# A change to a kernel

A Trainium2 kernel in raw Bass. Each change is traced through the code before it is run; then its result is given, and at the end why.

## The kernel

This version passes the check below. Parts that the changes do not touch are left out, as marked.

~~~python
from contextlib import ExitStack
import concourse.bass as bass
from concourse import mybir
F32 = mybir.dt.float32
F16 = mybir.dt.float16
BF16 = mybir.dt.bfloat16
I16 = mybir.dt.int16
I32 = mybir.dt.int32
ALU = mybir.AluOpType
ACT = mybir.ActivationFunctionType
AX = mybir.AxisListType
P = 128
# ... lines 13 to 16 left out
class Link:
    def __init__(self, eng, sem):
        self.eng, self.sem, self.base, self.k = eng, sem, 0, 0
    def loop(self, i, per):
        self.start, self.per = self.base + self.k, per
        self.base = self.start + i * per
        self.k = 0
    def end_loop(self, n):
        assert self.k == self.per, (self.k, self.per)
        self.base, self.k = self.start + n * self.per, 0
    def __call__(self, ins, wait=True):
        ins.then_inc(self.sem, 1)
        self.k += 1
        if wait:
            self.eng.wait_ge(self.sem, self.base + self.k)
def build(nc, x, src, dst, typ, wf, wb, wloop, bf, bb, bself, w1, att_src, att_dst, b1, out):
    N, D = x.shape
    H, F_HEAD = att_src.shape
    R = wf.shape[0]
    E = src.shape[0]
    NB = -(-N // P)
    HALF = 8
# ... lines 39 to 44 stand in the diff
    TQ = T // 16
    IT2 = T // 16
    ARENA = 85120 // 4
    WREG = max(R * 2 * D, NB * D, 2 * T * H)
    SB = 7
    assert NB % SB == 0
    OB = 8
    OG = (NB - 1) // OB
    FULL = E // P
    REST = E - FULL * P
    with ExitStack() as ctx:
        def sb(name, shape, dt):
            return ctx.enter_context(nc.sbuf_tensor(name, shape, dt))
        def sem(name):
            return ctx.enter_context(nc.semaphore(name))
        bank = [ctx.enter_context(nc.psum_tensor(f"bank{i}", [P, 512], F32)) for i in range(8)]
        iota_row = sb("iota_row", [P, T], F16)
        iota_part = sb("iota_part", [P, 1], F32)
        ident16 = sb("ident16", [P, P], F16)
        ident32 = sb("ident32", [P, P], F32)
# ... lines 65 to 70 stand in the diff
            size = {F32: 4, I32: 4, F16: 2, BF16: 2}[dt]
            n = 1
            for d in shape:
                n *= d
            words = -(-n * size // 4)
            assert at % 4 == 0 and at // 4 + words <= ARENA, (at, words)
            v = arena[:, at // 4:at // 4 + words]
            if dt != F32:
                v = v.bitcast(dt)
            v = v[:, 0:n]
            if len(shape) == 2:
                v = v.rearrange("p (a b) -> p a b", b=shape[1])
            if len(shape) == 3:
                v = v.rearrange("p (a b c) -> p a b c", b=shape[1], c=shape[2])
            return v, at + 4 * words
        col, at = carve(0, [3, TG * P], I32)
        sort_at = at
# ... lines 88 to 95 stand in the diff
        oloc, at = carve(at, [STEP, P], F16)
        oblk, at = carve(at, [STEP, NB], F16)
        olocT16, at = carve(at, [STEP, P], F16)
        olocT32, at = carve(at, [STEP, P], F32)
        oblkT_all, at = carve(at, [STEP, P], F16)
        oblkT = oblkT_all[0:64]
# ... lines 102 to 113 stand in the diff
        ckb, at = carve(at, [T], F32)
        sort_end = at
        accf, at = carve(0, [NB * (D + H)], F32)
        rows, at = carve(at, [16, D + H], F32)
        acc0 = accf[:, 0:NB * D]
        oh, at = carve(at, [16, P], F32)
        ohT, at = carve(at, [16, P], F32)
        segmax, at1 = carve(0, [TQ * P], F32)
        locT, at1 = carve(at1, [TQ * P], F16)
# ... lines 123 to 127 left out
        wrel = wreg[:, 0:R * 2 * D].rearrange("p (r c o) -> p r c o", c=2, o=D)
# ... lines 129 to 134 left out
        sblk = [sb(f"sblk{s}", [P, T], I16) for s in range(2)]
        deg = [sb(f"deg{s}", [P, NB], F32) for s in range(2)]
        inv = [sb(f"inv{s}", [P, NB], F32) for s in range(2)]
# ... lines 138 to 144 left out
        minus1 = sb("minus1", [P, 1], F32)
        xin = sb("xin", [P, D], F32)
        xh = sb("xh", [P, D], F32)
        hT = sb("hT", [P, 2, P], F32)
        stage = sb("stage", [P, 2, 4 * D], F32)
# ... lines 150 to 173 left out
        hTd = scratch("hTd", (NB * P, 2 * P))
# ... lines 175 to 184 left out
        dv = sem("dv")
        a_oh = sem("a_oh")
        a_used = sem("a_used")
# ... lines 188 to 190 left out
        s_oh = sem("s_oh")
        s_tr = sem("s_tr")
        s_trcopied = sem("s_trcopied")
        s_c = sem("s_c")
        s_h = sem("s_h")
        s_g = sem("s_g")
        s_eq = sem("s_eq")
        s_rk = sem("s_rk")
        s_pos = sem("s_pos")
        p_oh = sem("p_oh")
# ... lines 201 to 206 left out
        w_in = sem("w_in")
        wb_in = sem("wb_in")
# ... lines 209 to 218 left out
        hT_in = sem("hT_in")
        loop_psum = sem("loop_psum")
        self_ready = sem("self_ready")
        self_out = sem("self_out")
# ... lines 223 to 229 stand in the diff
        oh_ready = sem("oh_ready")
        agg_done = sem("agg_done")
        acc_free = sem("acc_free")
# ... lines 233 to 270 left out
        pace = sem("pace")
# ... lines 272 to 274 left out
        w_all = sem("w_all")
# ... lines 276 to 280 left out
        gathered = [sem(f"gathered{u}") for u in range(16)]
        stage_sem = [[sem(f"table_out{s}_{j}") for j in range(2)] for s in range(2)]
# ... lines 283 to 289 left out
        def _(sp):
# ... lines 291 to 310 left out
            sp.dma_start(wrel, wf.rearrange("r (c i) o -> i r c o", i=P)).then_inc(w_in, 16)
            def table_rows(s, it):
                rows_of = table[s].rearrange("(n r) d -> n (r d)", r=R)
                for j in range(4):
                    sp.wait_ge(rel_copied, 8 * (s * NB + it) + 2 * (j + 1))
                    sp.dma_start(rows_of[bass.ds(it * P, P), j * 4 * D:(j + 1) * 4 * D], stage[:, j % 2, :]).then_inc(stage_sem[s][j % 2], 16)
            with sp.Fori(0, NB) as it:
                sp.wait_ge(xin_used, it + 1)
                sp.dma_start(xin[:, :], xpad[bass.ds(it * P, P), :]).then_inc(xin_in, 16)
                sp.wait_ge(hT_ready, it + 1)
                sp.dma_start(hTd[bass.ds(it * P, P), :], hT[:, :, :].rearrange("p c n -> p (c n)")).then_inc(hT_out, 16)
# ... lines 322 to 337 stand in the diff
                sp.wait_ge(n_grow, it + 1)
                sp.dma_start(gtab[bass.ds(it * P, P), :], grow[:, 0:D + H]).then_inc(n_out, 16)
                sp.dma_start(stab[bass.ds(it * P, P), :], grow[:, D:D + H]).then_inc(n_out, 16)
# ... lines 341 to 350 left out
        def _(pool):
            link = Link(pool, consts)
            pool.iota(iota_row[:, :], pattern=[[1, T]], base=0, channel_multiplier=0, allow_small_or_imprecise_dtypes=True).then_inc(consts, 1)
            pool.iota(iota_part[:, :], pattern=[[0, 1]], base=0, channel_multiplier=1, allow_small_or_imprecise_dtypes=True).then_inc(consts, 1)
            link.base = 2
            link(pool.memset(ident16[:, :], 0.0))
            link(pool.affine_select(out=ident16[:, :], in_=ident16[:, :], compare_op=ALU.not_equal, fill=1.0, base=0, pattern=[[-1, P]], channel_multiplier=1))
# ... lines 358 to 368 stand in the diff
                    for h in range(2):
                        half = 2 * (k * IT2 + it) + h
                        pool.wait_ge(free, half + 1)
                        pool.sem_inc(pace, 1)
                        pool.tensor_copy(idxst[:, h, :], idx[:, bass.ds(it * 16 + h * HALF, HALF)]).then_inc(idx_copied, 1)
                        pool.wait_ge(idx_copied, half + 1)
                        pool.sem_inc(pace, 1)
# ... lines 376 to 381 stand in the diff
                    pool.wait_ge(stage_sem[s][q], 16 * (2 * NB + 1))
                gather(s, table[s], lambda u: rows[:, u, 0:D], sidx[s], rows_free)
            pool.wait_ge(n_out, 32 * NB + 32)
            pool.wait_ge(idx_ready, 1)
# ... lines 386 to 392 stand in the diff
                act.wait_ge(col_psum, n + 1)
                nc.scalar.copy(col[:, n // TG, (n % TG) * P:(n % TG + 1) * P], bank[n % 2][:, 0:P]).then_inc(col_taken, 1)
            act.wait_ge(var_ready, 1)
            nc.scalar.activation(rstd[:, :], mv[:, :, 1], ACT.Sqrt, bias=eps[:, 0:1]).then_inc(std_ready, 1)
            act.wait_ge(consts, NCONST)
            act.sem_inc(hT_out, 16)
# ... lines 399 to 432 stand in the diff
            with act.Fori(0, NB) as it:
                act.wait_ge(n_T, it + 1)
                nc.scalar.activation(hT[:, :, :], bank[0][:, 0:2 * P].rearrange("p (c n) -> p c n", n=P), ACT.Relu).then_inc(n_hT, 1)
                act.wait_ge(n_out, 32 * (it + 1))
                act.sem_inc(pace, 1)
                act.wait_ge(n_psum, it + 1)
                nc.scalar.copy(grow[:, :], bank[1][:, 0:D + 2 * H]).then_inc(n_grow, 1)
            with act.Fori(0, IT2) as it:
                for h in range(2):
                    for u in range(h * HALF, (h + 1) * HALF):
                        act.wait_ge(gathered[u], 16 * (2 * IT2 + it + 1))
# ... lines 444 to 459 left out
            with act.Fori(0, IT2) as it:
# ... lines 461 to 466 left out
                for h in range(2):
                    for u in range(h * HALF, (h + 1) * HALF):
                        act.wait_ge(gathered[u], 16 * (3 * IT2 + it + 1))
                    act.sem_inc(pace, 1)
                    nc.scalar.copy(rows[:, h * HALF:(h + 1) * HALF, D:D + H], score[:, h * HALF:(h + 1) * HALF, :]).then_inc(weights_in, 1)
        @block.tensor
        def _(pe):
            pe.wait_ge(consts, NCONST)
            pe.wait_ge(nat_ready, 1)
            for n in range(NG):
                if n >= 2:
# ... lines 478 to 483 stand in the diff
                if s:
                    pe.wait_ge(p_taken, s)
                nc.tensor.matmul(bank[6][:, 0:NB], zero16[:, 0:P], zero16[:, 0:NB], start=True, stop=False)
# ... lines 487 to 493 stand in the diff
                nc.tensor.matmul(bank[6][:, 0:NB], zero16[:, 0:P], zero16[:, 0:NB], start=False, stop=True).then_inc(a_done, 1)
# ... lines 495 to 563 stand in the diff
                        mm.then_inc(p_used, 1)
                for c in range(2):
# ... lines 566 to 584 stand in the diff
                    mm = nc.tensor.transpose(bank[0][:, c * P:(c + 1) * P], xh[:, c * P:(c + 1) * P], ident32[:, :])
                mm.then_inc(n_T, 1)
                pe.wait_ge(n_hT, it + 1)
                pe.wait_ge(n_used, it + 1)
                for c in range(2):
                    mm = nc.tensor.matmul(bank[1][:, 0:D + 2 * H], hT[:, c, :], w1x[:, c, :], start=(c == 0), stop=(c == 1))
                mm.then_inc(n_psum, 1)
            pe.wait_ge(gm_T, 1)
            nc.tensor.transpose(bank[2][0:H, 0:P], gmd[:, :], ident32[:, :]).then_inc(gm_mm, 1)
# ... lines 594 to 596 left out
            with pe.Fori(0, TQ) as q:
                pe.wait_ge(f_stage, q + 1)
                for j in range(2):
                    mm = nc.tensor.transpose(bank[0][:, j * P:(j + 1) * P], stg[:, j, :], ident32[:, :])
# ... lines 601 to 604 left out
            with pe.Fori(0, IT2) as it:
                for h in range(2):
                    pe.wait_ge(oh_ready, 16 * (2 * IT2 + it) + HALF * (h + 1))
                    for u in range(HALF):
                        mm = nc.tensor.matmul(bank[2 + h][:, u * H:(u + 1) * H], oh[:, h * HALF + u, :],
# ... lines 610 to 612 left out
            with pe.Fori(0, IT2) as it:
                for q in range(4):
# ... lines 615 to 617 left out
                    for u in range(4):
                        mm = nc.tensor.transpose(bank[q % 2][:, u * P:(u + 1) * P], oh[:, 4 * q + u, :], ident32[:, :])
                    mm.then_inc(l_T, 1)
                pe.wait_ge(l_ohT, 4 * it + 4)
                for u in range(16):
                    if u % HALF == 0:
                        blks = load_blocks(mybir.EngineType.PE, 0, it * 16 + u)
                    blk = blks[u % HALF]
                    mm = nc.tensor.matmul(bank[2][:, u * 2 * H:(u + 1) * 2 * H], ohT[:, u, :],
                                          tab2[:, bass.ds(blk * 2 * H, 2 * H)], start=True, stop=True)
                mm.then_inc(l_look, 1)
                for h in range(2):
# ... lines 630 to 636 stand in the diff
        @block.vector
        def _(dve):
            V = nc.vector
            link = Link(dve, dv)
            V.memset(nat[:, 1:3, :, :], 0).then_inc(dv, 1)
            link.base = 1
# ... lines 643 to 665 left out
            dve.wait_ge(w_all, 16 * 8)
            for c in range(2):
                for j in range(2):
                    link(V.tensor_tensor(xh[:, :], w1x[:, c, 0:D], att_rows[:, j, :], ALU.mult))
                    link(V.tensor_reduce(w1x[:, c, D + j * H:D + (j + 1) * H], xh[:, :].rearrange("p (h f) -> p h f", h=H), AX.X, ALU.add))
            dve.sem_inc(xin_used, 1)
            dve.sem_inc(self_out, 16)
            dve.wait_ge(consts, NCONST)
# ... lines 674 to 708 stand in the diff
                dve.wait_ge(b_tot, 2 * (s + 1))
                link(V.tensor_scalar(toti[:, :], bank[7][:, 0:NB], 127.0, None, ALU.add))
                link(V.tensor_scalar(toti[:, :], toti[:, :], 7, None, ALU.arith_shift_right))
                link(V.tensor_copy(tot[:, :], toti[:, :]))
# ... lines 713 to 743 stand in the diff
                            dve.sem_inc(xin_used, 1)
                            dve.wait_ge(loop_psum, it + 1)
                            V.scalar_tensor_tensor(selfst[:, :], bank[7][:, 0:D], 2.0, selfst[:, :], ALU.mult, ALU.add).then_inc(self_ready, 1)
                link.end_loop(ITS)
# ... lines 748 to 774 stand in the diff
                link(V.tensor_scalar(inv[s][:, :], deg[s][:, :], 1.0, None, ALU.max))
# ... lines 776 to 782 stand in the diff
            def blocks_of(s, t):
                return load_blocks(mybir.EngineType.DVE, s, t)
            dve.wait_ge(acc_in, 16)
            for s in range(2):
                with dve.Fori(0, IT2) as it:
                    for h in range(2):
                        dve.wait_ge(rows_free, 2 * (s * IT2 + it) + h + 1)
                        dve.sem_inc(pace, 1)
                        blks = blocks_of(s, it * 16 + h * HALF)
                        one_hots_ready(s, it, h)
                        for u in range(h * HALF, (h + 1) * HALF):
                            blk = blks[u % HALF]
# ... lines 795 to 803 stand in the diff
                for s in range(2):
                    a = acc0[:, bass.ds(b * D, D)]
                    link(V.scalar_tensor_tensor(a, bias_rows[:, 1 + s, :], has[s][:, bass.ds(b, 1)], a, ALU.mult, ALU.add))
            link.end_loop(NB)
# ... lines 808 to 877 left out
            with dve.Fori(0, IT2) as it:
# ... lines 879 to 889 left out
                def message(u):
                    dve.wait_ge(gathered[u], 16 * (3 * IT2 + it + 1))
                    r = rows[:, u, 0:D].rearrange("p (h f) -> p h f", h=H)
                    V.tensor_tensor(r, r, score[:, u, :].unsqueeze(2).to_broadcast([P, H, F_HEAD]), ALU.mult).then_inc(msg_ready, 1)
                def add(u, blk):
# ... lines 895 to 901 stand in the diff
                    for u in range(h * HALF, (h + 1) * HALF):
                        message(u)
                        if u % HALF >= 2:
                            add(u - 2, blks[u % HALF - 2])
# ... lines 906 to 912 stand in the diff
            link(V.reciprocal(rden[:, :, :], rden[:, :, :]))
            dve.wait_ge(x1_in, 16)
            groups = [(g * OB, OB) for g in range(OG)] + [(NB - 1, 1)]
            for b0, n in groups:
                for b in range(b0, b0 + n):
                    r = af[:, b, 0:D].rearrange("p (h f) -> p h f", h=H)
                    link(V.tensor_tensor(r, r, rden[:, b, :].unsqueeze(2).to_broadcast([P, H, F_HEAD]), ALU.mult), wait=False)
                    link(V.tensor_tensor(x_all[:, b, :], x_all[:, b, :], bias_rows[:, 3, :], ALU.add))
# ... lines 921 to 938 left out
~~~

## The check

Each version is built for the chip and then run in the instruction-level simulator with its race detector on. The run must end, and the outputs must be finite and agree with the reference within bounds. A version can fail by a data race, a semaphore race, a deadlock, NaN or inf, wrong values, a read of memory that it has not written, or a refusal by the build. The simulator fills memory that was never written with NaN and refuses most reads of bytes that still belong to an earlier tile.

## Change 1, to the kernel above

~~~diff
--- before.py
+++ after.py
@@ -39,6 +39,8 @@
     STEP = 2 * HALF
     ET = -(-E // (P * STEP)) * STEP
     ITS = ET // STEP
+    EC = ET + STEP
+    STEPS = 2 * ITS + 2
     TG = -(-ET // P)
     T = -(-(E // P + NB) // 16) * 16
     TH = T // 2
@@ -65,6 +67,7 @@
         before16 = sb("before16", [P, P], F16)
         above32 = sb("above32", [P, P], F32)
         ones32 = sb("ones32", [P, P], F32)
+        ones16 = sb("ones16", [P, P], F16)
         zero16 = sb("zero16", [P, 512], F16)
         arena = sb("arena", [P, ARENA], F32)
         def carve(at, shape, dt):
@@ -88,8 +91,8 @@
         nat, at = carve(at, [3, TG, P], I32)
         natf, at = carve(at, [3, TG, P], F32)
         at = sort_at
-        keyloc, at = carve(at, [ET], F32)
-        keyblk, at = carve(at, [ET], F32)
+        keyloc, at = carve(at, [EC], F32)
+        keyblk, at = carve(at, [EC], F32)
         pay, at = carve(at, [3, ET], F32)
         tmpi, at = carve(at, [2, ET], I32)
         posf, at = carve(at, [ET], F32)
@@ -102,12 +105,13 @@
         hist, at = carve(at, [STEP, NB], F32)
         gsel, at = carve(at, [HALF, NB], F32)
         gs, at = carve(at, [HALF], F32)
-        rk, at = carve(at, [STEP], F32)
-        junk, at = carve(at, [P], F16)
+        equal, at = carve(at, [HALF, P], F16)
+        blkT, at = carve(at, [T], F16)
         cnt, at = carve(at, [NB], F32)
         tot, at = carve(at, [NB], F32)
         toti, at = carve(at, [NB], I32)
         tend, at = carve(at, [NB], F32)
+        tendT, at = carve(at, [1], F32)
         ohi, at = carve(at, [4, T], F16)
         olo, at = carve(at, [4, 3 * P], F16)
         olo = olo.rearrange("p a (k e) -> p a k e", e=P)
@@ -223,7 +227,13 @@
         self_stored = sem("self_stored")
         rel_psum = sem("rel_psum")
         rel_copied = sem("rel_copied")
-        node_mm_done = sem("node_mm_done")
+        tend_ready = sem("tend_ready")
+        tend_psum = sem("tend_psum")
+        tend_cmp = sem("tend_cmp")
+        blk_psum = sem("blk_psum")
+        blk_taken = sem("blk_taken")
+        s_wide = sem("s_wide")
+        s_rank = sem("s_rank")
         acc_in = sem("acc_in")
         idx_copied = sem("idx_copied")
         rows_free = sem("rows_free")
@@ -322,16 +332,16 @@
                 sp.wait_ge(self_ready, it + 1)
                 sp.dma_start(xself[bass.ds(it * P, P), :], selfst[:, :]).then_inc(self_out, 16)
                 table_rows(0, it)
-            sp.wait_ge(node_mm_done, NB)
+            sp.wait_ge(rel_psum, 8 * NB)
             sp.dma_start(wrel, wb.rearrange("r (c i) o -> i r c o", i=P)).then_inc(wb_in, 16)
             sp.wait_ge(hT_out, 16 * (NB + 1))
-            with sp.Fori(0, NB) as it:
-                sp.wait_ge(node_mm_done, NB + it)
-                sp.dma_start(hT[:, :, :].rearrange("p c n -> p (c n)"), hTd[bass.ds(it * P, P), :]).then_inc(hT_in, 16)
-                table_rows(1, it)
             sp.wait_ge(p_taken, 2)
             sp.wait_ge(self_out, 16 * (NB + 1))
             sp.dma_start(acc0.rearrange("p (b d) -> p b d", d=D), xself.rearrange("(b p) d -> p b d", p=P)).then_inc(acc_in, 16)
+            with sp.Fori(0, NB) as it:
+                sp.wait_ge(rel_psum, 8 * (NB + it))
+                sp.dma_start(hT[:, :, :].rearrange("p c n -> p (c n)"), hTd[bass.ds(it * P, P), :]).then_inc(hT_in, 16)
+                table_rows(1, it)
             sp.wait_ge(x1_ready, 1)
             sp.dma_start(x1d.rearrange("(b p) d -> p b d", p=P), acc0.rearrange("p (b d) -> p b d", d=D)).then_inc(x1_out, 16)
             with sp.Fori(0, NB) as it:
@@ -358,11 +368,12 @@
             link(pool.memset(ident32[:, :], 0.0))
             link(pool.affine_select(out=ident32[:, :], in_=ident32[:, :], compare_op=ALU.not_equal, fill=1.0, base=0, pattern=[[-1, P]], channel_multiplier=1))
             link(pool.memset(before16[:, :], 0.0))
-            link(pool.affine_select(out=before16[:, :], in_=before16[:, :], compare_op=ALU.is_gt, fill=-1.0, base=0, pattern=[[-1, P]], channel_multiplier=1))
+            link(pool.affine_select(out=before16[:, :], in_=before16[:, :], compare_op=ALU.is_gt, fill=-1.0, base=0, pattern=[[1, P]], channel_multiplier=-1))
             link(pool.memset(above32[:, :], 1.0))
             link(pool.affine_select(out=above32[:, :], in_=above32[:, :], compare_op=ALU.is_gt, fill=0.0, base=0, pattern=[[1, P]], channel_multiplier=-1))
             link(pool.memset(ones32[:, :], 1.0))
             link(pool.memset(zero16[:, :], 0.0))
+            link(pool.memset(ones16[:, :], 1.0))
             link(pool.memset(oblkT[:, :, :], 0.0))
             def gather(k, from_table, to, idx, free):
                 with pool.Fori(0, IT2) as it:
@@ -376,6 +387,16 @@
                         for u in range(HALF):
                             pool.indirect_dma_start(to(h * HALF + u), None, from_table,
                                                     bass.IndirectOffsetOnAxis(idxst[:, h, u:u + 1], 0)).then_inc(gathered[h * HALF + u], 16)
+            for s in range(2):
+                def widen(n, h):
+                    pool.wait_ge(s_trcopied, 2 * (s * (STEPS - 1) + n) + 1)
+                    pool.sem_inc(pace, 1)
+                    hs = slice(h * HALF, (h + 1) * HALF)
+                    pool.tensor_copy(olocT32[:, hs, :], olocT16[:, hs, :]).then_inc(s_wide, 1)
+                widen(0, 0)
+                with pool.Fori(0, ITS) as it:
+                    widen(2 * it + 1, 1)
+                    widen(2 * it + 2, 0)
             pool.wait_ge(p_taken, 2)
             for s in range(2):
                 for q in range(2):
@@ -386,7 +407,7 @@
             gather(2, stab, lambda u: ast[:, u, :], sidx[0], rows_free)
             pool.wait_ge(b_stage, TQ)
             gather(3, gtab, lambda u: rows[:, u, :], sidx[0], rows_free)
-        NCONST = 13
+        NCONST = 14
         @block.scalar
         def _(act):
             for n in range(NG):
@@ -399,34 +420,40 @@
             for s in range(2):
                 for q in range(2):
                     act.sem_inc(stage_sem[s][q], 16)
+            def relation_rows(s, it, groups, b0):
+                for g in groups:
+                    n = 8 * (s * NB + it) + g
+                    if g % 2 == 0:
+                        act.wait_ge(stage_sem[s][g // 2 % 2], 16 * (2 * it + g // 4 + 1))
+                        act.sem_inc(pace, 1)
+                    act.wait_ge(rel_psum, n + 1)
+                    nc.scalar.copy(stage[:, g // 2 % 2, (g % 2) * 2 * D:(g % 2 + 1) * 2 * D], bank[b0 + g % 2][:, :]).then_inc(rel_copied, 1)
             for s in range(2):
-                def relation_rows(it, groups):
-                    for g in groups:
-                        n = 8 * (s * NB + it) + g
-                        if g % 2 == 0:
-                            act.wait_ge(stage_sem[s][g // 2 % 2], 16 * (2 * it + g // 4 + 1))
-                            act.sem_inc(pace, 1)
-                        act.wait_ge(rel_psum, n + 1)
-                        nc.scalar.copy(stage[:, g // 2 % 2, (g % 2) * 2 * D:(g % 2 + 1) * 2 * D], bank[6 + g % 2][:, :]).then_inc(rel_copied, 1)
+                def turned(n, h):
+                    hs = slice(h * HALF, (h + 1) * HALF)
+                    act.wait_ge(s_tr, s * (STEPS - 1) + n + 1)
+                    nc.scalar.copy(olocT16[:, hs, :], bank[0][:, :].bitcast(F16).rearrange("p (t e) -> p t e", e=P)).then_inc(s_trcopied, 1)
+                    nc.scalar.copy(oblkT[0:NB, hs, :], bank[1][0:NB, :].bitcast(F16).rearrange("p (t e) -> p t e", e=P)).then_inc(s_trcopied, 1)
+                if s:
+                    act.wait_ge(s_wide, STEPS - 1)
+                turned(0, 0)
                 with act.Fori(0, ITS) as it:
                     for h in range(2):
-                        step = 2 * (s * ITS + it) + h
-                        hs = slice(h * HALF, (h + 1) * HALF)
-                        act.wait_ge(s_tr, step + 1)
-                        t16 = bank[0][:, :].bitcast(F16).rearrange("p (t e) -> p t e", e=P)
-                        nc.scalar.copy(olocT16[:, hs, :], t16).then_inc(s_trcopied, 1)
-                        nc.scalar.copy(olocT32[:, hs, :], t16).then_inc(s_trcopied, 1)
-                        nc.scalar.copy(oblkT[0:NB, hs, :], bank[1][0:NB, :].bitcast(F16).rearrange("p (t e) -> p t e", e=P)).then_inc(s_trcopied, 1)
+                        n = 2 * it + h + 1
+                        act.wait_ge(s_eq, s * 2 * ITS + n)
+                        act.wait_ge(s_rank, s * 2 * ITS + n)
+                        for c in range(2):
+                            nc.scalar.activation(equal[:, 4 * c:4 * c + 4, :], bank[4 + c][:, :].rearrange("p (t e) -> p t e", e=P), ACT.Relu,
+                                                 bias=minus1[:, 0:1]).then_inc(s_rk, 1)
+                        turned(n, (h + 1) % 2)
                         if h == 0 and s == 0:
                             act.wait_ge(hT_out, 16 * (it + 1))
                             act.wait_ge(xT_psum, it + 1)
                             nc.scalar.activation(hT[:, :, :], bank[6][:, 0:2 * P].rearrange("p (c n) -> p c n", n=P), ACT.Relu).then_inc(hT_ready, 1)
-                        act.wait_ge(s_eq, step + 1)
-                        for u in range(HALF):
-                            nc.scalar.activation(junk, bank[4 + u // 4][:, (u % 4) * P:(u % 4 + 1) * P], ACT.Relu, bias=minus1[:, 0:1],
-                                                 accum_out=rk[:, h * HALF + u:h * HALF + u + 1]).then_inc(s_rk, 1)
-                            act.wait_ge(s_rk, step * HALF + u + 1)
-                        relation_rows(it, range(4 * h, 4 * h + 4))
+                        if s == 0:
+                            relation_rows(0, it, range(4 * h, 4 * h + 4), 6)
+            with act.Fori(0, NB) as it:
+                relation_rows(1, it, range(8), 0)
             act.wait_ge(var_ready, 2)
             nc.scalar.activation(rstd[:, :], mv[:, :, 1], ACT.Sqrt, bias=eps[:, 0:1]).then_inc(std_ready, 1)
             act.sem_inc(n_out, 32)
@@ -478,6 +505,14 @@
                     pe.wait_ge(col_taken, n - 1)
                 nc.tensor.transpose(bank[n % 2][:, 0:P], natf[:, n // TG, n % TG, :], ident32[:, :]).then_inc(col_psum, 1)
             pe.wait_ge(col_taken, NG)
+            def relations(s, it, groups, b0):
+                for g in groups:
+                    n = 8 * (s * NB + it) + g
+                    if g > 1 or s == 1:
+                        pe.wait_ge(rel_copied, n - 1)
+                    for c in range(2):
+                        mm = nc.tensor.matmul(bank[b0 + g % 2][:, :], hT[:, c, :], wrel[:, 2 * g:2 * g + 2, c, :], start=(c == 0), stop=(c == 1))
+                    mm.then_inc(rel_psum, 1)
             pe.sem_inc(a_used, 2)
             pe.sem_inc(p_used, 4)
             for s in range(2):
@@ -487,7 +522,7 @@
                 with pe.Fori(0, ITS) as it:
                     for h in range(2):
                         step = 2 * (s * ITS + it) + h
-                        pe.wait_ge(a_oh, step + 1)
+                        pe.wait_ge(a_oh, (HALF + 1) * (step + 1))
                         for u in range(h * HALF, h * HALF + HALF):
                             mm = nc.tensor.matmul(bank[6][:, 0:NB], oloc[:, u, :], oblk[:, u, :], start=False, stop=False)
                         mm.then_inc(a_used, 1)
@@ -495,69 +530,75 @@
                 pe.wait_ge(b_cnt, s + 1)
                 nc.tensor.matmul(bank[7][:, 0:NB], ones32[:, :], cnt[:, :], start=True, stop=True).then_inc(b_tot, 1)
                 nc.tensor.matmul(bank[7][:, 64:64 + NB], above32[:, :], cnt[:, :], start=True, stop=True).then_inc(b_tot, 1)
-                pe.wait_ge(w_in if s == 0 else wb_in, 16)
-                pe.wait_ge(w_all, 16 * 8)
-                def relations(it, groups):
-                    for g in groups:
-                        n = 8 * (s * NB + it) + g
-                        if g > 1:
-                            pe.wait_ge(rel_copied, n - 1)
-                        for c in range(2):
-                            mm = nc.tensor.matmul(bank[6 + g % 2][:, :], hT[:, c, :], wrel[:, 2 * g:2 * g + 2, c, :], start=(c == 0), stop=(c == 1))
-                        mm.then_inc(rel_psum, 1)
+                pe.wait_ge(tend_ready, s + 1)
+                nc.tensor.transpose(bank[4][0:NB, 0:P], tend[:, :], ident32[:, :]).then_inc(tend_psum, 1)
+                pe.wait_ge(tend_cmp, s + 1)
+                for c in range(2):
+                    mm = nc.tensor.matmul(bank[4 + c][:, 0:TH], ones16[0:NB - 1, :], blkT[0:NB - 1, c * TH:(c + 1) * TH], start=True, stop=True)
+                mm.then_inc(blk_psum, 1)
+                pe.wait_ge(blk_taken, 2 * (s + 1))
+                def turn(n, h):
+                    pe.wait_ge(s_oh, (HALF + 1) * (s * STEPS + n + 1))
+                    t16 = bank[0][:, :].bitcast(F16).rearrange("p (t e) -> p t e", e=P)
+                    b16 = bank[1][:, :].bitcast(F16).rearrange("p (t e) -> p t e", e=P)
+                    for u in range(HALF):
+                        nc.tensor.transpose(t16[:, u, :], oloc[:, h * HALF + u, :], ident16[:, :])
+                        mm = nc.tensor.transpose(b16[0:NB, u, :], oblk[:, h * HALF + u, :], ident16[:, :])
+                    mm.then_inc(s_tr, 1)
+                    for u in range(HALF):
+                        mm = nc.tensor.matmul(bank[2][:, u * NB:(u + 1) * NB], oloc[:, h * HALF + u, :], oblk[:, h * HALF + u, :], start=True, stop=True)
+                    mm.then_inc(s_c, 1)
+                turn(0, 0)
+                if s == 0:
+                    pe.wait_ge(w_in, 16)
+                    pe.wait_ge(w_all, 16 * 8)
+                    pe.sem_inc(s_rank, 1)
                 with pe.Fori(0, ITS) as it:
                     for h in range(2):
-                        step = 2 * (s * ITS + it) + h
-                        us = range(h * HALF, h * HALF + HALF)
-                        pe.wait_ge(s_oh, step + 1)
-                        t16 = bank[0][:, :].bitcast(F16).rearrange("p (t e) -> p t e", e=P)
-                        b16 = bank[1][:, :].bitcast(F16).rearrange("p (t e) -> p t e", e=P)
-                        for u in us:
-                            nc.tensor.transpose(t16[:, u % HALF, :], oloc[:, u, :], ident16[:, :])
-                            mm = nc.tensor.transpose(b16[0:NB, u % HALF, :], oblk[:, u, :], ident16[:, :])
-                        mm.then_inc(s_tr, 1)
-                        for u in us:
-                            q = u % HALF
-                            mm = nc.tensor.matmul(bank[2][:, q * NB:(q + 1) * NB], oloc[:, u, :], oblk[:, u, :], start=True, stop=True)
-                        mm.then_inc(s_c, 1)
+                        n = 2 * it + h + 1
+                        pe.wait_ge(s_trcopied, 2 * (s * (STEPS - 1) + n))
+                        for u in range(HALF):
+                            o = bank[4 + u // 4][:, (u % 4) * P:(u % 4 + 1) * P]
+                            q = h * HALF + u
+                            nc.tensor.matmul(o, olocT16[:, q, :], olocT16[:, q, :], start=True, stop=False)
+                            nc.tensor.matmul(o, oblkT[:, q, :], oblkT[:, q, :], start=False, stop=False)
+                            mm = nc.tensor.matmul(o, ident16[:, :], before16[:, :], start=False, stop=True)
+                        mm.then_inc(s_eq, 1)
+                        pe.wait_ge(s_h, HALF * (s * (STEPS - 1) + n))
+                        turn(n, (h + 1) % 2)
                         if h == 0 and s == 0:
                             pe.wait_ge(xh_ready, it + 1)
                             for c in range(2):
                                 mm = nc.tensor.transpose(bank[6][:, c * P:(c + 1) * P], xh[:, c * P:(c + 1) * P], ident32[:, :])
                             mm.then_inc(xT_psum, 1)
-                        pe.wait_ge(s_trcopied, 3 * (step + 1))
-                        for u in us:
-                            q = u % HALF
-                            o = bank[4 + q // 4][:, (q % 4) * P:(q % 4 + 1) * P]
-                            nc.tensor.matmul(o, olocT16[:, u, :], olocT16[:, u, :], start=True, stop=False)
-                            nc.tensor.matmul(o, oblkT[:, u, :], oblkT[:, u, :], start=False, stop=False)
-                            mm = nc.tensor.matmul(o, ident16[:, :], before16[:, :], start=False, stop=True)
-                        mm.then_inc(s_eq, 1)
-                        pe.wait_ge(s_h, (step + 1) * HALF)
-                        for u in us:
-                            q = u % HALF
-                            mm = nc.tensor.matmul(bank[3][:, q * NB:(q + 1) * NB], olocT32[:, u, :], hist[:, u, :], start=True, stop=True)
+                        pe.wait_ge(s_wide, s * (STEPS - 1) + n)
+                        for u in range(HALF):
+                            q = h * HALF + u
+                            nc.tensor.matmul(bank[3][:, u * NB:(u + 1) * NB], olocT32[:, q, :], hist[:, q, :], start=True, stop=True)
+                        pe.wait_ge(s_rk, 2 * (s * 2 * ITS + n))
+                        for u in range(HALF):
+                            c = HALF * NB + u
+                            mm = nc.tensor.matmul(bank[3][:, c:c + 1], equal[:, u, :], ones16[:, 0:1], start=True, stop=True)
                         mm.then_inc(s_g, 1)
+                        pe.sem_inc(s_rank, 1)
                         if h == 0 and s == 0:
                             pe.wait_ge(hT_ready, it + 1)
                             for c in range(2):
                                 mm = nc.tensor.matmul(bank[7][:, 0:D], hT[:, c, :], wl[:, c, :], start=(c == 0), stop=(c == 1))
                             mm.then_inc(loop_psum, 1)
                             pe.wait_ge(self_ready, it + 1)
-                        if h == 0 and s == 1:
-                            pe.wait_ge(hT_in, 16 * (it + 1))
-                        relations(it, range(4 * h, 4 * h + 4))
-                        if h == 1:
-                            pe.wait_ge(rel_copied, 8 * (s * NB + it) + 8)
-                            pe.sem_inc(node_mm_done, 1)
-                        pe.wait_ge(s_rk, (step + 1) * HALF)
+                        if s == 0:
+                            relations(0, it, range(4 * h, 4 * h + 4), 6)
+                            if h == 1:
+                                pe.wait_ge(rel_copied, 8 * (it + 1))
                 pe.wait_ge(s_pos, s + 1)
+                pe.wait_ge(s_trcopied, 2 * (s + 1) * (STEPS - 1))
                 for c in range(2):
                     for k in range(3):
                         nc.tensor.matmul(bank[2 * k + c][:, 0:TH], zero16[:, 0:P], zero16[:, 0:TH], start=True, stop=False)
                 with pe.Fori(0, ET // 4) as it:
                     for u in range(4):
-                        pe.wait_ge(p_oh, 4 * (s * (ET // 4) + it) + u + 1)
+                        pe.wait_ge(p_oh, 4 * (4 * (s * (ET // 4) + it) + u + 1))
                         for k in range(3):
                             for c in range(2):
                                 mm = nc.tensor.matmul(bank[2 * k + c][:, 0:TH], olo[:, u, k, :], ohi[:, u, c * TH:(c + 1) * TH], start=False, stop=False)
@@ -566,19 +607,26 @@
                     for k in range(3):
                         mm = nc.tensor.matmul(bank[2 * k + c][:, 0:TH], zero16[:, 0:P], zero16[:, 0:TH], start=False, stop=True)
                 mm.then_inc(p_done, 1)
-            def sum_tiles(k):
-                with pe.Fori(0, IT2) as it:
-                    for h in range(2):
-                        half = 2 * (k * IT2 + it) + h
-                        for u in range(h * HALF, (h + 1) * HALF):
-                            pe.wait_ge(oh_ready, HALF * half + u % HALF + 1)
-                            pe.wait_ge(gathered[u], 16 * (k * IT2 + it + 1))
-                            pe.wait_ge(acc_free, 16 * (k * IT2 + it) + u + 1)
-                            nc.tensor.matmul(bank[u % 8][:, 0:D], oh[:, u, :], rows[:, u, 0:D], start=True, stop=True).then_inc(agg_done, 1)
-                        pe.wait_ge(agg_done, 16 * (k * IT2 + it) + (h + 1) * HALF)
-                        pe.sem_inc(rows_free, 1)
-            for k in range(2):
-                sum_tiles(k)
+            def sum_tiles(k, it, nodes):
+                for h in range(2):
+                    half = 2 * (k * IT2 + it) + h
+                    for u in range(h * HALF, (h + 1) * HALF):
+                        pe.wait_ge(oh_ready, HALF * half + u % HALF + 1)
+                        pe.wait_ge(gathered[u], 16 * (k * IT2 + it + 1))
+                        pe.wait_ge(acc_free, 16 * (k * IT2 + it) + u + 1)
+                        nc.tensor.matmul(bank[4 + u % 4][:, 0:D], oh[:, u, :], rows[:, u, 0:D], start=True, stop=True).then_inc(agg_done, 1)
+                        if nodes and u % 2:
+                            relations(1, it, [u // 2], 0)
+                    pe.wait_ge(agg_done, 16 * (k * IT2 + it) + (h + 1) * HALF)
+                    pe.sem_inc(rows_free, 1)
+            pe.wait_ge(wb_in, 16)
+            with pe.Fori(0, NB) as it:
+                pe.wait_ge(hT_in, 16 * (it + 1))
+                sum_tiles(0, it, True)
+            with pe.Fori(NB, IT2) as it:
+                sum_tiles(0, it, False)
+            with pe.Fori(0, IT2) as it:
+                sum_tiles(1, it, False)
             with pe.Fori(0, NB) as it:
                 pe.wait_ge(n_xh, it + 1)
                 for c in range(2):
@@ -630,7 +678,7 @@
                     for u in range(h * HALF, (h + 1) * HALF):
                         pe.wait_ge(msg_ready, 16 * it + u + 1)
                         pe.wait_ge(weights_in, 2 * it + h + 1)
-                        pe.wait_ge(acc_free, 16 * (2 * IT2 + it) + u + 1 - 4)
+                        pe.wait_ge(acc_free, 16 * (2 * IT2 + it) + u + 1)
                         nc.tensor.matmul(bank[4 + u % 4][:, 0:D + H], oh[:, u, :], rows[:, u, :], start=True, stop=True).then_inc(agg_done, 1)
                     pe.wait_ge(agg_done, 16 * (2 * IT2 + it) + (h + 1) * HALF)
                     pe.sem_inc(rows_free, 1)
@@ -674,35 +722,34 @@
             dve.wait_ge(col_taken, NG)
             for s in range(2):
                 key, other = (col[:, s, 0:ET], col[:, 1 - s, 0:ET])
+                link(V.memset(keyblk[:, ET:EC], -1.0), wait=False)
+                link(V.memset(keyloc[:, ET:EC], 0.0), wait=False)
                 ty = col[:, 2, 0:ET]
                 link(V.tensor_scalar(tmpi[:, 0, :], key, 7, None, ALU.arith_shift_right), wait=False)
                 link(V.tensor_scalar(tmpi[:, 1, :], key, 127, None, ALU.bitwise_and))
-                link(V.tensor_copy(keyblk[:, :], tmpi[:, 0, :]), wait=False)
-                link(V.tensor_copy(keyloc[:, :], tmpi[:, 1, :]))
+                link(V.tensor_copy(keyblk[:, 0:ET], tmpi[:, 0, :]), wait=False)
+                link(V.tensor_copy(keyloc[:, 0:ET], tmpi[:, 1, :]))
                 link(V.tensor_scalar(posf[:, :], key, 0.0, None, ALU.is_ge))
-                link(V.scalar_tensor_tensor(pay[:, 0, :], keyloc[:, :], 1.0, posf[:, :], ALU.add, ALU.mult))
+                link(V.scalar_tensor_tensor(pay[:, 0, :], keyloc[:, 0:ET], 1.0, posf[:, :], ALU.add, ALU.mult))
                 link(V.scalar_tensor_tensor(pay[:, 1, :], other, 16.0, ty, ALU.mult, ALU.add))
                 link(V.tensor_tensor(tmpi[:, 0, :], pay[:, 1, :], posf[:, :], ALU.mult))
                 link(V.tensor_scalar(tmpi[:, 1, :], tmpi[:, 0, :], 1023, None, ALU.bitwise_and))
                 link(V.tensor_copy(pay[:, 1, :], tmpi[:, 1, :]))
                 link(V.tensor_scalar(tmpi[:, 1, :], tmpi[:, 0, :], 10, None, ALU.arith_shift_right))
                 link(V.tensor_copy(pay[:, 2, :], tmpi[:, 1, :]))
-                def one_hots(it, h, per_link):
-                    q = h * HALF
-                    for u in range(q, q + HALF):
-                        V.tensor_scalar(oloc[:, u, :], iota_row[:, 0:P], keyloc[:, bass.ds(it * STEP + u, 1)], None, ALU.is_equal).then_inc(dv, 1)
-                        link.k += 1
-                    kb = keyblk[:, bass.ds(it * STEP + q, HALF)].unsqueeze(2).to_broadcast([P, HALF, NB])
+                def local_one_hots(t, h, done):
+                    for u in range(HALF):
+                        V.tensor_scalar(oloc[:, h * HALF + u, :], iota_row[:, 0:P], keyloc[:, bass.ds(t + u, 1)], None, ALU.is_equal).then_inc(done, 1)
+                def block_one_hots(t, h, done):
+                    kb = keyblk[:, bass.ds(t, HALF)].unsqueeze(2).to_broadcast([P, HALF, NB])
                     ib = iota_row[:, 0:NB].unsqueeze(1).to_broadcast([P, HALF, NB])
-                    return V.tensor_tensor(oblk[:, q:q + HALF, :], ib, kb, ALU.is_equal)
+                    V.tensor_tensor(oblk[:, h * HALF:(h + 1) * HALF, :], ib, kb, ALU.is_equal).then_inc(done, 1)
                 with dve.Fori(0, ITS) as it:
-                    link.loop(it, 2 * HALF + 2)
                     for h in range(2):
-                        step = 2 * (s * ITS + it) + h
-                        dve.wait_ge(a_used, step + 1)
-                        link(one_hots(it, h, None))
-                        dve.sem_inc(a_oh, 1)
-                link.end_loop(ITS)
+                        dve.wait_ge(a_used, 2 * (s * ITS + it) + h + 1)
+                        dve.sem_inc(pace, 1)
+                        local_one_hots(it * STEP + h * HALF, h, a_oh)
+                        block_one_hots(it * STEP + h * HALF, h, a_oh)
                 dve.wait_ge(a_done, s + 1)
                 link(V.tensor_copy(cnt[:, :], bank[6][:, 0:NB]))
                 V.tensor_copy(deg[s][:, :], cnt[:, :]).then_inc(b_cnt, 1)
@@ -713,31 +760,39 @@
                 link(V.tensor_tensor_scan(tend[:, :], tot[:, :], tot[:, :], 0.0, ALU.add, ALU.bypass))
                 link(V.tensor_tensor(tot[:, :], tend[:, :], tot[:, :], ALU.subtract))
                 link(V.scalar_tensor_tensor(hist[:, 0, :], tot[:, :], 128.0, bank[7][:, 64:64 + NB], ALU.mult, ALU.add))
-                link(V.memset(ckb[:, :], 0.0))
-                for b in range(NB - 1):
-                    link(V.scalar_tensor_tensor(ckb[:, :], iota_row[:, :], tend[:, b:b + 1], ckb[:, :], ALU.is_ge, ALU.add))
-                link(V.tensor_copy(sblk[s][:, :], ckb[:, :]))
-                PER = 2 * (HALF + 1 + 3) + (1 if s == 0 else 0)
+                dve.sem_inc(tend_ready, 1)
+                dve.wait_ge(tend_psum, s + 1)
+                link(V.tensor_copy(tendT[0:NB, :], bank[4][0:NB, 0:1]))
+                V.tensor_scalar(blkT[0:NB, :], iota_row[0:NB, :], tendT[0:NB, 0:1], None, ALU.is_ge).then_inc(tend_cmp, 1)
+                dve.wait_ge(blk_psum, s + 1)
+                for c in range(2):
+                    V.tensor_copy(sblk[s][:, c * TH:(c + 1) * TH], bank[4 + c][:, 0:TH]).then_inc(blk_taken, 1)
+                def count_on(n, h, first=False):
+                    for u in range(HALF):
+                        q = h * HALF + u
+                        if u or not first:
+                            dve.wait_ge(s_h, HALF * (s * (STEPS - 1) + n) + u)
+                        V.tensor_tensor(hist[:, (q + 1) % STEP, :], hist[:, q, :], bank[2][:, u * NB:(u + 1) * NB], ALU.add).then_inc(s_h, 1)
+                for n in range(2):
+                    local_one_hots(n * HALF, n, s_oh)
+                    block_one_hots(n * HALF, n, s_oh)
+                dve.wait_ge(s_c, s * (STEPS - 1) + 1)
+                count_on(0, 0, first=s == 0)
                 with dve.Fori(0, ITS) as it:
-                    link.loop(it, PER)
+                    link.loop(it, 2 * 3 + (1 if s == 0 else 0))
                     if s == 0:
                         dve.wait_ge(xin_in, 16 * (it + 1))
                         V.tensor_scalar(xh[:, :], xin[:, :], mv2[:, bass.ds(2 * it, 1)], rstd[:, bass.ds(it, 1)], ALU.subtract, ALU.mult).then_inc(xh_ready, 1)
                     for h in range(2):
-                        step = 2 * (s * ITS + it) + h
-                        q = h * HALF
-                        link(one_hots(it, h, None))
-                        dve.sem_inc(s_oh, 1)
-                        dve.wait_ge(s_c, step + 1)
-                        for u in range(HALF):
-                            n = q + u
-                            V.tensor_tensor(hist[:, (n + 1) % STEP, :], hist[:, n, :], bank[2][:, u * NB:(u + 1) * NB], ALU.add).then_inc(s_h, 1)
-                            dve.wait_ge(s_h, step * HALF + u + 1)
-                        dve.wait_ge(s_g, step + 1)
-                        link(V.tensor_tensor(gsel[:, :, :], bank[3][:, 0:HALF * NB].rearrange("p (t b) -> p t b", b=NB), oblk[:, q:q + HALF, :], ALU.mult))
+                        n = 2 * it + h + 1
+                        local_one_hots(it * STEP + (h + 2) * HALF, h, s_oh)
+                        dve.wait_ge(s_g, s * 2 * ITS + n)
+                        link(V.tensor_tensor(gsel[:, :, :], bank[3][:, 0:HALF * NB].rearrange("p (t b) -> p t b", b=NB), oblk[:, h * HALF:(h + 1) * HALF, :], ALU.mult))
+                        block_one_hots(it * STEP + (h + 2) * HALF, h, s_oh)
                         link(V.tensor_reduce(gs[:, :], gsel[:, :, :], AX.X, ALU.add))
-                        dve.wait_ge(s_rk, (step + 1) * HALF)
-                        link(V.tensor_tensor(posf[:, bass.ds(it * STEP + q, HALF)], gs[:, :], rk[:, q:q + HALF], ALU.add))
+                        link(V.tensor_tensor(posf[:, bass.ds(it * STEP + h * HALF, HALF)], gs[:, :], bank[3][:, HALF * NB:HALF * (NB + 1)], ALU.add))
+                        dve.wait_ge(s_c, s * (STEPS - 1) + n + 1)
+                        count_on(n, (h + 1) % 2)
                         if h == 0 and s == 0:
                             dve.wait_ge(self_out, 16 * (it + 1))
                             link(V.tensor_tensor(selfst[:, :], xin[:, :], bias_rows[:, 0, :], ALU.add))
@@ -748,27 +803,25 @@
                 link(V.tensor_copy(tmpi[:, 0, :], posf[:, :]))
                 link(V.tensor_scalar(tmpi[:, 1, :], tmpi[:, 0, :], 7, None, ALU.arith_shift_right), wait=False)
                 link(V.tensor_copy(posf[:, :], tmpi[:, 0, :]))
-                link(V.tensor_copy(keyblk[:, :], tmpi[:, 1, :]), wait=False)
+                link(V.tensor_copy(keyblk[:, 0:ET], tmpi[:, 1, :]), wait=False)
                 link(V.tensor_scalar(tmpi[:, 0, :], tmpi[:, 0, :], 127, None, ALU.bitwise_and))
-                link(V.tensor_copy(keyloc[:, :], tmpi[:, 0, :]))
+                link(V.tensor_copy(keyloc[:, 0:ET], tmpi[:, 0, :]))
                 dve.sem_inc(s_pos, 1)
                 with dve.Fori(0, ET // 4) as it:
                     for u in range(4):
                         dve.wait_ge(p_used, 4 * (s * (ET // 4) + it) + u + 1)
                         t = bass.ds(it * 4 + u, 1)
-                        V.tensor_scalar(ohi[:, u, :], iota_row[:, :], keyblk[:, t], None, ALU.is_equal).then_inc(dv, 1)
+                        dve.sem_inc(pace, 1)
+                        V.tensor_scalar(ohi[:, u, :], iota_row[:, :], keyblk[:, t], None, ALU.is_equal).then_inc(p_oh, 1)
                         for k in range(3):
-                            V.tensor_scalar(olo[:, u, k, :], iota_row[:, 0:P], keyloc[:, t], pay[:, k, t], ALU.is_equal, ALU.mult).then_inc(dv, 1)
-                        n = 16 * it + 4 * u + 4
-                        dve.wait_ge(dv, link.base + link.k + n)
-                        dve.sem_inc(p_oh, 1)
-                link.base += 4 * ET
+                            V.tensor_scalar(olo[:, u, k, :], iota_row[:, 0:P], keyloc[:, t], pay[:, k, t], ALU.is_equal, ALU.mult).then_inc(p_oh, 1)
                 dve.wait_ge(p_done, s + 1)
                 for c in range(2):
                     cs = slice(c * TH, (c + 1) * TH)
                     link(V.tensor_scalar(sloc[s][:, cs], bank[c][:, 0:TH], -1.0, None, ALU.add))
                     link(V.tensor_copy(ckb[:, cs], bank[2 + c][:, 0:TH]))
                     link(V.scalar_tensor_tensor(sidx[s][:, cs], bank[4 + c][:, 0:TH], 1024.0, ckb[:, cs], ALU.mult, ALU.add))
+                dve.wait_ge(s_wide, (s + 1) * (STEPS - 1))
                 dve.sem_inc(p_taken, 1)
             for s in range(2):
                 link(V.tensor_scalar(has[s][:, :], deg[s][:, :], 0.0, None, ALU.is_gt), wait=False)
@@ -776,7 +829,7 @@
                 link(V.reciprocal(inv[s][:, :], inv[s][:, :]))
                 link(V.tensor_tensor(inv[s][:, :], inv[s][:, :], has[s][:, :], ALU.mult))
             dve.sem_inc(rows_free, 2)
-            dve.sem_inc(acc_free, 8)
+            dve.sem_inc(acc_free, 4)
             def one_hots_ready(s, it, h):
                 for u in range(h * HALF, (h + 1) * HALF):
                     V.tensor_scalar(oh[:, u, :], iota_row[:, 0:P], sloc[s][:, bass.ds(it * 16 + u, 1)], None, ALU.is_equal).then_inc(oh_ready, 1)
@@ -795,9 +848,9 @@
                             a = acc0[:, bass.ds(blk * D, D)]
                             tg = 16 * (s * IT2 + it) + u
                             dve.wait_ge(agg_done, tg + 1)
-                            dve.wait_ge(acc_free, 8 + tg)
-                            V.scalar_tensor_tensor(a, bank[u % 8][:, 0:D], inv[s][:, bass.ds(blk, 1)], a, ALU.mult, ALU.add).then_inc(acc_free, 1)
-            dve.wait_ge(acc_free, 8 + 2 * T)
+                            dve.wait_ge(acc_free, 4 + tg)
+                            V.scalar_tensor_tensor(a, bank[4 + u % 4][:, 0:D], inv[s][:, bass.ds(blk, 1)], a, ALU.mult, ALU.add).then_inc(acc_free, 1)
+            dve.wait_ge(acc_free, 4 + 2 * T)
             acc3 = acc0.rearrange("p (b d) -> p b d", d=D)
             with dve.Fori(0, NB) as b:
                 link.loop(b, 2)
@@ -895,7 +948,7 @@
                     a = accf[:, bass.ds(blk * (D + H), D + H)]
                     tg = 16 * (2 * IT2 + it) + u
                     dve.wait_ge(agg_done, tg + 1)
-                    dve.wait_ge(acc_free, 8 + tg)
+                    dve.wait_ge(acc_free, 4 + tg)
                     V.tensor_tensor(a, a, bank[4 + u % 4][:, 0:D + H], ALU.add).then_inc(acc_free, 1)
                 for h in range(2):
                     blks = blocks_of(0, it * 16 + h * HALF)
@@ -906,7 +959,7 @@
                     add(u - 1, blks[HALF - 2])
                     add(u, blks[HALF - 1])
             link.end_loop(IT2)
-            dve.wait_ge(acc_free, 8 + 3 * T)
+            dve.wait_ge(acc_free, 4 + 3 * T)
             dve.sem_inc(fin_start, 1)
             af = accf.rearrange("p (b d) -> p b d", d=D + H)
             link(V.tensor_scalar(rden[:, :, :], af[:, :, D:D + H], TINY, None, ALU.max))
~~~

### Trace

1. The hunks in order.
- Constants: `EC = ET + STEP`, `STEPS = 2 * ITS + 2`, a new `ones16`.
- Arena: `keyloc` and `keyblk` grow to EC. `rk` and `junk` give way to `equal`, `blkT` and `tendT`.
- Semaphores: seven are added and `node_mm_done` goes.
- SP: `acc_in` moves before the second hT/table loop, which now waits on `rel_psum`.
- Pool: `before16` is flipped, `ones16` is set, and `widen` fills `olocT32`.
- ACT: `equal` replaces the accumulated rank, the transposes run a tile ahead, and relation 1 moves after the sorts, on banks 0/1.
- PE: `turn` pipeline, block numbers through banks 4/5, rank in bank 3, relation 1 inside `sum_tiles`, sums in banks 4..7.
- DVE: one-hots count directly on `a_oh`, `s_oh`, `p_oh`; `count_on`; `acc_free` starts at 4.

2. Constants. Two iotas, four memset/select pairs (ident16, ident32, before16, above32), then ones32, zero16, ones16 and oblkT give 2+8+4 = 14 = NCONST. It closes.

3. Does the arena still fit? N and E are not printed. The pipeline needs ITS = NB, and SB = 7 must divide NB. With NB = 49, ET = 784, T = 848, TG = 7, the bytes are:
- col 10752, two keys 6400, pay 9408, tmpi 6272, posf 3136: 35968.
- oloc 4096, oblk 1568, olocT16 4096, olocT32 8192, oblkT 4096: 58016.
- hist 3136, gsel 1568, gs 32, equal 2048, blkT 1696, four NB arrays 784, tendT 4: 67284.
- ohi 6784, olo 3072, ckb 3392: 80532, under 85120.

nat/natf end at 10752+21504 = 32256, below oblkT, so Pool's early memset of oblkT touches nothing live. `ones16` costs 256 bytes.

4. Is the rank still right? `before16[p,j]` keeps 0 where j-p > 0 and is -1 elsewhere. `equal[p,j]` = relu(matches + before - 1) is 1 only for two matches and j > p. The matmul with lhsT = equal sums over p, giving for m the number of equal p < m. That is the old rank. Column `HALF * NB + u` reaches 399 < 512, inside bank 3.

5. Block numbers. `tend` is transposed to bank 4 after `tend_ready`, which follows a waited link. DVE copies column 0, waits, and writes `blkT[0:NB]`. PE sums NB-1 rows with ones16, the old count. PE rewrites bank 4 only after `tend_cmp` and again only after `blk_taken` 2(s+1). TH = 424 fits a bank. The sblk writes reach DVE's later reads through blk_taken, PE, then `s_c`.

6. Tile counts. DVE makes 2 + 2*ITS = STEPS tiles, 9 increments each. PE turns 1 + 2*ITS = STEPS-1. PE waits 9*(s*STEPS+n+1), while s_c, s_tr and s_wide use STEPS-1 and s_h uses 8*(STEPS-1). The last one-hot starts at ET-16+24 = ET+8 and ends at EC, inside the memset tail. First trip n=1: PE needs s_trcopied 2, s_h 8, s_oh 18, all made by the prologue. Last trip n=2*ITS: s_oh 9*(2ITS+1), made one trip earlier.

7. Can DVE overwrite one-hots under PE? At n it writes tile n+1 into half h, last read by turn(n-1, h). DVE already waited `s_c` >= n before count_on(n-1), and the transposes precede those matmuls in PE order. oblk[h] is rewritten after gsel's waited link. It closes.

8. hist and bank 2. PE reads hist of half h after s_h 8n. count_on(n) writes the other half's entries 1..7 and entry h*8, after `s_g` n. PE rewrites bank 2 in turn(n) after s_h 8n. Bank 3 is rewritten after that same wait, and count_on(n-1) follows the posf link of trip n-1. It closes.

9. `pe.sem_inc(s_rank, 1)` follows matmuls that PE has not waited for. Can ACT overwrite `equal` while PE reads it? The Trainium skill's PSUM page warns that a sequencer increment is not completion. But ACT also waits `s_eq` n, attached to matmuls issued after the rank matmuls of n-1, and that page says matmuls start and complete in program order. s_eq alone therefore orders the write. Counts: one initial, one per trip; s=1, n=1 needs 2ITS+1, exactly what exists.

10. olocT16 and olocT32. Pool's widen(m) waits the odd count, the olocT16 copy of tile m; ACT's increments come in order. Its target half was read for tile m-2 in trip m-1, before turn(m), whose s_tr gates ACT. ACT overwriting olocT16 of tile m-2 follows turn(m), and PE in trip m-1 waited s_wide for m-1 tiles, which includes tile m-2. Across s, ACT waits s_wide STEPS-1. The last widen is waited for before p_taken.

11. Banks 0, 1, 4, 5, 6, 7. turn(n) follows s_trcopied 2n. The eq matmuls of n+1 follow s_rk 2n. Bank 6 holds xT, then relation g=0 after hT_ready. Bank 7 holds the loop product, then g=1 after self_ready. `rel_copied` 8(it+1) guards the next trip and the s=1 counting. The bank-2 reads of the last count_on precede s_pos; its own s_h is not waited, but later DVE links are, and the Trainium skill states VectorE's queue is strict FIFO.

12. Could the moved relations deadlock? SP loads wb at rel_psum 8NB, acc after p_taken 2, then hT at rel_psum 8(NB+it). PE waits wb_in, hT_in, then gathered; the first gather needs only table 0. Groups u//2 for odd u are 0..7 per trip. n = 8NB needs rel_copied 8NB-1, present. ACT's stage wait opens on its initial 16, and the next needs SP's table rows. DVE needs acc_in, no longer behind that loop. Gather 1 waits for all of stage_sem[1], produced during sum 0. With IT2 = 53 > 49, `Fori(NB, IT2)` is legal. No cycle appears.

13. Is stage still being read by table 0's DMA when relation 1 writes it? The first relation 1 matmul follows `gathered[0]` and `gathered[1]`, issued after Pool waited for stage_sem[0] in full. It closes. Bank 0 is reused for n_T after sum 1, whose gathers need all the relation copies.

14. acc_free. Matmul tg waits tg+1 with 4 initial, so add tg-4 is done: four banks, four slots. The message phase lags its adds by two, and its bounds 4+tg and 4+3T agree. p_oh: 4 per edge column, waits 4*(4*(...)+u+1); the removed `link.base += 4 * ET` matches increments taken off dv. DVE's link makes 6 (+1 for s=0) increments per trip, equal to `per`.

15. Uses of node_mm_done, rk or acc_free in the omitted parts cannot be read. In the printed lines every removed name is gone. The riskiest access is ACT's rewrite of `equal` behind a bare sequencer increment; `act.wait_ge(s_eq, s * 2 * ITS + n)` closes it through PE order. No fault was found, so the forecast is a pass.

Verdict before the run: it passes the check (chance of passing: 80 in 100).

### Result

The version passed the check.

## Why change 1 passed

A near version failed with a data race:

~~~text
RaceCondition: Single-core race (core 0)
WRITE(arena) without proper synchronization with prior op READ(arena) which is Pool instruction #217, but this WRITE is only synchronized with Pool instructions through #216. The current op is SDMA packets on HWDGE queue of SP (qSPDynamicHW) engines 0,1,2,3,4,5,6,7,8,9,10,11,12,13,14,15 (#365 on engine 0).
Prior Instruction I-323 :  PL TensorCopy out=[dt.float32@arena_set+11432:[[21280, 128], [1, 1024]]] in=[dt.float16@arena_set+20816:[[42560, 128], [1, 1024]]]  update:S[s_wide]++1
[cut]
~~~

From that version to this one:

~~~diff
--- before.py
+++ after.py
@@ -822,4 +822,5 @@
                     link(V.tensor_copy(ckb[:, cs], bank[2 + c][:, 0:TH]))
                     link(V.scalar_tensor_tensor(sidx[s][:, cs], bank[4 + c][:, 0:TH], 1024.0, ckb[:, cs], ALU.mult, ALU.add))
+                dve.wait_ge(s_wide, (s + 1) * (STEPS - 1))
                 dve.sem_inc(p_taken, 1)
             for s in range(2):
~~~

The weak point is the last `widen(2 * it + 2, 0)` of the second sort. It is the widen of tile 2*ITS, and nothing on PE waits for it: the last `pe.wait_ge(s_wide, s * (STEPS - 1) + n)` has n = 2*ITS, one short of the STEPS-1 = 2*ITS+1 widens per sort. Before this line, `p_taken` could therefore reach 2 with that Pool copy still running. SP then issues the DMA into `acc0`, which starts at arena byte 0 and, with NB = 49 and D = 256, ends at byte 50176.

The near version's message shows this pair. Instruction I-323, Pool TensorCopy with `update:S[s_wide]++1`, reads float16 offset 20816, byte 41632: `olocT16`, half 0. It writes float32 offset 11432, byte 45728: `olocT32`, half 0. Both lie under `acc0`. SP's DMA was synchronized only through Pool #216, one before #217. That it is the `acc0` load is likely; the message does not name the source line.

`dve.wait_ge(s_wide, (s + 1) * (STEPS - 1))` before `dve.sem_inc(p_taken, 1)` makes `p_taken` cover the last copy. The rule, from the message and code: whoever reuses an arena region must be ordered after every engine's last access to it.

The trace in hindsight. The forecast was right. Step 10 decided it: "The last widen is waited for before p_taken" is the near version's missing line, though it does not name the `acc0` DMA that needs it. Step 15 ranked the `equal` rewrite as riskiest; its closing by `s_eq` holds. Recounted: 14 constants, the 80532-byte sum, 9*(2ITS+1) for `s_oh`, 2ITS+1 for `s_rank`, 6 or 7 links per trip. The message's offsets 41632 and 45728 match step 3's layout. Step 3's T = 848 and step 12's IT2 = 53 rest on an assumed E; step 15 names the left-out parts. The pass settles for the checker the doubts over deadlock, leftover names and space; it does not settle the chip.

To carry over. When a copy moves to another engine and runs a tile ahead, compare the last tile's completion count with every wait before its arena bytes are reused; a consumer that waits one tile short leaves the last copy unordered unless something else, such as another wait, covers it.
